# Bounds checks on the GpSimd indirect gathers and scatters of the routed expert lists

A Trainium2 kernel in raw Bass, reviewed for correctness before it was run.

## The reference

~~~python
import numpy as np
import jax
import jax.numpy as jnp
def _softmax(x, axis=-1):
    return jax.nn.softmax(x, axis=axis)
def _gelu(x):
    return jax.nn.gelu(x, approximate=True)
def _silu(x):
    return jax.nn.silu(x)
def _sigmoid(x):
    return jax.nn.sigmoid(x)
def _layernorm(x, axis=-1, eps=1e-05):
    m = jnp.mean(x, axis=axis, keepdims=True)
    v = jnp.var(x, axis=axis, keepdims=True)
    return (x - m) / jnp.sqrt(v + eps)
def _scatter_add(tgt, idx, src, axis=0):
    return tgt.at[idx].add(src)
def _segment_sum(src, seg, n):
    return jax.ops.segment_sum(src, seg, n)
kernel_name = 'mk_macaron_d1_jaxref_r8_708acc'
def setup_inputs(seed: int=0):
    np.random.seed(seed)
    _w = jnp.asarray
    def _L0_attn_setup():
        import jax, jax.numpy as jnp
        import numpy as np
        HIDDEN = 128
        BATCH = 4
        SEQ = 256
        def _dense(key, din, dout):
            kw, _ = jax.random.split(key)
            W = jax.random.normal(kw, (din, dout), dtype=jnp.float32) * 0.02
            b = jnp.zeros((dout,), dtype=jnp.float32)
            return (W, b)
        def _forward(x, Wg, bg, Wi, bi, A, Bp, Cp, Dp, gamma, beta, Wfg, bfg, Wfu, bfu, Wfd, bfd, Wo, bo):
            B, T, D = x.shape
            silu = jax.nn.silu
            gate = silu(x @ Wg + bg)
            u = gate * (x @ Wi + bi)
            t = jnp.arange(T, dtype=jnp.float32)[:, None]
            kernel = Bp * jnp.power(A[None, :], t)
            fft_len = 1 << int(np.ceil(np.log2(2 * T - 1)))
            Uf = jnp.fft.rfft(u, n=fft_len, axis=1)
            Kf = jnp.fft.rfft(kernel, n=fft_len, axis=0)
            y = jnp.fft.irfft(Uf * Kf[None], n=fft_len, axis=1)[:, :T, :]
            y = Cp * y + Dp * u
            mu = jnp.mean(y, axis=-1, keepdims=True)
            var = jnp.mean(jnp.square(y - mu), axis=-1, keepdims=True)
            y = (y - mu) * jax.lax.rsqrt(var + 0.001) * gamma + beta
            y = silu(y @ Wfg + bfg) * (y @ Wfu + bfu) @ Wfd + bfd
            return y @ Wo + bo
        key = jax.random.key(seed)
        ks = jax.random.split(key, 12)
        D = HIDDEN
        x = jax.random.normal(ks[0], (BATCH, SEQ, D), dtype=jnp.float32)
        Wg, bg = _dense(ks[1], D, D)
        Wi, bi = _dense(ks[2], D, D)
        A = -0.5 + 0.1 * jax.random.normal(ks[3], (D,), dtype=jnp.float32)
        Bp = 0.05 * jax.random.normal(ks[4], (D,), dtype=jnp.float32)
        Cp = 0.05 * jax.random.normal(ks[5], (D,), dtype=jnp.float32)
        Dp = jnp.zeros((D,), dtype=jnp.float32)
        gamma = jnp.ones((D,), dtype=jnp.float32)
        beta = jnp.zeros((D,), dtype=jnp.float32)
        Wfg, bfg = _dense(ks[6], D, D)
        Wfu, bfu = _dense(ks[7], D, D)
        Wfd, bfd = _dense(ks[8], D, D)
        Wo, bo = _dense(ks[9], D, D)
        return {'x': x, 'Wg': Wg, 'bg': bg, 'Wi': Wi, 'bi': bi, 'A': A, 'Bp': Bp, 'Cp': Cp, 'Dp': Dp, 'gamma': gamma, 'beta': beta, 'Wfg': Wfg, 'bfg': bfg, 'Wfu': Wfu, 'bfu': bfu, 'Wfd': Wfd, 'bfd': bfd, 'Wo': Wo, 'bo': bo}
    _L0_attn_in = _L0_attn_setup()
    def _L0_ffn_setup():
        import jax, jax.numpy as jnp
        import numpy as np
        D = 128
        H = 512
        E = 12
        K = 3
        B, S = (1, 256)
        key = jax.random.key(seed)
        ks = jax.random.split(key, 6)
        scale = 0.02
        x = jax.random.normal(ks[0], (B, S, D), dtype=jnp.float32)
        Wg = jax.random.normal(ks[1], (D, E), dtype=jnp.float32) * scale
        Wup = jax.random.normal(ks[2], (E, D, H), dtype=jnp.float32) * scale
        bup = jax.random.normal(ks[3], (E, H), dtype=jnp.float32) * scale
        Wdown = jax.random.normal(ks[4], (E, H, D), dtype=jnp.float32) * scale
        bdown = jax.random.normal(ks[5], (E, D), dtype=jnp.float32) * scale
        return {'x': x, 'Wg': Wg, 'Wup': Wup, 'bup': bup, 'Wdown': Wdown, 'bdown': bdown}
    _L0_ffn_in = _L0_ffn_setup()
    _d = {'L0_attn_x': _L0_attn_in['x'], 'L0_attn_Wg': _L0_attn_in['Wg'], 'L0_attn_bg': _L0_attn_in['bg'], 'L0_attn_Wi': _L0_attn_in['Wi'], 'L0_attn_bi': _L0_attn_in['bi'], 'L0_attn_A': _L0_attn_in['A'], 'L0_attn_Bp': _L0_attn_in['Bp'], 'L0_attn_Cp': _L0_attn_in['Cp'], 'L0_attn_Dp': _L0_attn_in['Dp'], 'L0_attn_gamma': _L0_attn_in['gamma'], 'L0_attn_beta': _L0_attn_in['beta'], 'L0_attn_Wfg': _L0_attn_in['Wfg'], 'L0_attn_bfg': _L0_attn_in['bfg'], 'L0_attn_Wfu': _L0_attn_in['Wfu'], 'L0_attn_bfu': _L0_attn_in['bfu'], 'L0_attn_Wfd': _L0_attn_in['Wfd'], 'L0_attn_bfd': _L0_attn_in['bfd'], 'L0_attn_Wo': _L0_attn_in['Wo'], 'L0_attn_bo': _L0_attn_in['bo'], 'L0_ffn_Wg': _L0_ffn_in['Wg'], 'L0_ffn_Wup': _L0_ffn_in['Wup'], 'L0_ffn_bup': _L0_ffn_in['bup'], 'L0_ffn_Wdown': _L0_ffn_in['Wdown'], 'L0_ffn_bdown': _L0_ffn_in['bdown']}
    _x0 = _d['L0_attn_x']
    _d['L0_attn_x'] = jax.random.normal(jax.random.fold_in(jax.random.key(seed), 1), (8, 512, 128), dtype=_x0.dtype)
    del _x0
    return _d
def reference(L0_attn_x, L0_attn_Wg, L0_attn_bg, L0_attn_Wi, L0_attn_bi, L0_attn_A, L0_attn_Bp, L0_attn_Cp, L0_attn_Dp, L0_attn_gamma, L0_attn_beta, L0_attn_Wfg, L0_attn_bfg, L0_attn_Wfu, L0_attn_bfu, L0_attn_Wfd, L0_attn_bfd, L0_attn_Wo, L0_attn_bo, L0_ffn_Wg, L0_ffn_Wup, L0_ffn_bup, L0_ffn_Wdown, L0_ffn_bdown):
    def _L0_attn_ref(x, Wg, bg, Wi, bi, A, Bp, Cp, Dp, gamma, beta, Wfg, bfg, Wfu, bfu, Wfd, bfd, Wo, bo):
        import jax, jax.numpy as jnp
        import numpy as np
        HIDDEN = 128
        BATCH = 4
        SEQ = 256
        def _dense(key, din, dout):
            kw, _ = jax.random.split(key)
            W = jax.random.normal(kw, (din, dout), dtype=jnp.float32) * 0.02
            b = jnp.zeros((dout,), dtype=jnp.float32)
            return (W, b)
        def _forward(x, Wg, bg, Wi, bi, A, Bp, Cp, Dp, gamma, beta, Wfg, bfg, Wfu, bfu, Wfd, bfd, Wo, bo):
            B, T, D = x.shape
            silu = jax.nn.silu
            gate = silu(x @ Wg + bg)
            u = gate * (x @ Wi + bi)
            t = jnp.arange(T, dtype=jnp.float32)[:, None]
            kernel = Bp * jnp.power(A[None, :], t)
            fft_len = 1 << int(np.ceil(np.log2(2 * T - 1)))
            Uf = jnp.fft.rfft(u, n=fft_len, axis=1)
            Kf = jnp.fft.rfft(kernel, n=fft_len, axis=0)
            y = jnp.fft.irfft(Uf * Kf[None], n=fft_len, axis=1)[:, :T, :]
            y = Cp * y + Dp * u
            mu = jnp.mean(y, axis=-1, keepdims=True)
            var = jnp.mean(jnp.square(y - mu), axis=-1, keepdims=True)
            y = (y - mu) * jax.lax.rsqrt(var + 0.001) * gamma + beta
            y = silu(y @ Wfg + bfg) * (y @ Wfu + bfu) @ Wfd + bfd
            return y @ Wo + bo
        return _forward(x, Wg, bg, Wi, bi, A, Bp, Cp, Dp, gamma, beta, Wfg, bfg, Wfu, bfu, Wfd, bfd, Wo, bo)
    def _L0_ffn_ref(x, Wg, Wup, bup, Wdown, bdown):
        import jax, jax.numpy as jnp
        import numpy as np
        D = 128
        H = 512
        E = 12
        K = 3
        B, S = (1, 256)
        gate_logits = jnp.einsum('bsd,de->bse', x, Wg)
        topw, sel = jax.lax.top_k(gate_logits, K)
        topw = jax.nn.softmax(topw.astype(jnp.float32), axis=-1).astype(x.dtype)
        cw = jnp.einsum('bsk,bske->bse', topw, jax.nn.one_hot(sel, E, dtype=x.dtype))
        h = jax.nn.gelu(jnp.einsum('bsd,edh->ebsh', x, Wup) + bup[:, None, None, :], approximate=False)
        y = jnp.einsum('ebsh,ehd->ebsd', h, Wdown) + bdown[:, None, None, :]
        return jnp.einsum('bse,ebsd->bsd', cw, y)
    x = L0_attn_x
    x = x + 0.5 * _L0_ffn_ref(_layernorm(x, axis=-1), L0_ffn_Wg, L0_ffn_Wup, L0_ffn_bup, L0_ffn_Wdown, L0_ffn_bdown)
    x = x + _L0_attn_ref(_layernorm(x, axis=-1), L0_attn_Wg, L0_attn_bg, L0_attn_Wi, L0_attn_bi, L0_attn_A, L0_attn_Bp, L0_attn_Cp, L0_attn_Dp, L0_attn_gamma, L0_attn_beta, L0_attn_Wfg, L0_attn_bfg, L0_attn_Wfu, L0_attn_bfu, L0_attn_Wfd, L0_attn_bfd, L0_attn_Wo, L0_attn_bo)
    x = x + 0.5 * _L0_ffn_ref(_layernorm(x, axis=-1), L0_ffn_Wg, L0_ffn_Wup, L0_ffn_bup, L0_ffn_Wdown, L0_ffn_bdown)
    return x
_drawn_inputs = setup_inputs
def setup_inputs(seed=0):
    import zlib
    import numpy as np
    out = dict(_drawn_inputs(seed))
    spreads = {'L0_attn_bg': (0.0, 0.1),
     'L0_attn_bi': (0.0, 0.1),
     'L0_attn_Dp': (0.0, 0.1),
     'L0_attn_gamma': (1.0, 0.2),
     'L0_attn_beta': (0.0, 0.1),
     'L0_attn_bfg': (0.0, 0.1),
     'L0_attn_bfu': (0.0, 0.1),
     'L0_attn_bfd': (0.0, 0.1),
     'L0_attn_bo': (0.0, 0.1)}
    factors = {}
    for name, (base, spread) in spreads.items():
        noise = np.random.default_rng([zlib.crc32(name.encode()), seed]).standard_normal(out[name].shape)
        drawn = base * np.exp(spread * noise) if base else spread * noise
        out[name] = jnp.asarray(drawn.astype(out[name].dtype))
    for name, factor in factors.items():
        out[name] = (out[name] * factor).astype(out[name].dtype)
    return out
~~~

## The kernel before

This version passed the check below.

Parts that the change does not touch are left out, as marked.

~~~python
from contextlib import ExitStack
import concourse.bass as bass
from concourse import mybir
F32 = mybir.dt.float32
BF16 = mybir.dt.bfloat16
F16 = mybir.dt.float16
U32 = mybir.dt.uint32
I32 = mybir.dt.int32
ALU = mybir.AluOpType
ACT = mybir.ActivationFunctionType
AX = mybir.AxisListType
P = 128
D = 128
HID = 512
C = HID // P
E = 12
EX = E + 1
K = 3
T = 4096
NTT = T // P
NS = NTT // 4
NPH = 4
SEQS = ((0, 1, 2, 3), (4, 5, 6, 7), (0, 1, 2), (3, 4, 5, 6, 7))
AT = tuple(4 * s[0] for s in SEQS)
NT = tuple(4 * len(s) for s in SEQS)
FULL = K * NT[0] + E
NTL = (FULL, K * NTT + E - 1 - FULL) + tuple((K * n * P + E * (P - 1)) // P for n in NT[2:])
NG = tuple((n + 3) // 4 for n in NTL)
TILE0 = tuple(sum(NTL[:n]) for n in range(NPH))
GROUP0 = tuple(sum(NG[:n]) for n in range(NPH))
MT, ML = max(NT), max(NTL)
HS = 3
FRONT = (HS, 3, 2, 3)
GA = tuple(-((E * (P - 1) - (K * (AT[1] * (n == 1) + 4 * f) - FULL * (n == 1)) * P) // P) // 4 for n, f in enumerate(FRONT))
NA = tuple(4 * g for g in GA)
GM = -((E * (P - 1) - K * NT[0] * P) // P) // 4
NM = 4 * GM
NF, NB = 4 * HS, NT[0] - 4 * HS
CAP = MT * P + P
ROWS = E * CAP + P
DXW = D + 4
DX = (D, D, D, DXW)
YROWS = (NTL[0] * P, (NTL[0] - NM + NTL[1]) * P, NTL[2] * P)
OUTSIDE = 1.0e5
NW = 3
NXL = 3
NYS = 4
NROW = 7
NR = 4
ZERO = NTT * P // 2
BEYOND = 16384.0
RSQRT_SEED = float(0x5F3759DF)
R2, R1, R0 = 0.375145406, -3.335914569, 5.001549558
COUNTS = "worked out on the chip from counts of at most a list's tokens"
TILES = [(n, k) for n in range(NPH) for k in range(NTL[n])]
GROUPS = [(n, g) for n in range(NPH) for g in range(NG[n])]
NI = len(TILES)
NSC = 8
# ... lines 59 to 65 left out
FIRST = [("P", "WC", 0), ("PA", "TF", 0), ("PA", "TF", 1), ("P", "L", 0), ("PA", "TF", 2), ("P", "L", 1), ("P", "L", 2),
         ("PA", "B", 0), ("A", "N", 0), ("A", "N", 1), ("A", "N", 2), ("PA", "TF", 3), ("P", "KA", 0),
         ("A", "KA", 0), ("A", "RS", 0), ("A", "GL", 0), ("P", "IA", 0), ("P", "L", 3)]
SECOND = [("P", "KB", 0, 1), ("V", "R3", 0, 1), ("A", "N", 3, 2), ("V", "R4", 0, 2), ("V", "R5", 0, 2), ("V", "R6", 0, 3),
          ("V", "R7", 0, 3), ("V", "R7", 1, 3), ("V", "R7", 2, 3), ("V", "R7", 3, 3), ("V", "R8", 3, 4), ("P", "IB", 0, 6), ("V", "R9", 0, 7), ("V", "R10", 0, 7),
          ("V", "R11", 0, 12)]
THIRD = [("V", "ST", 4, 4), ("V", "ST", 5, 5), ("V", "ST", 6, 6), ("V", "ST", 7, 7), ("V", "RT", 0, 8),
# ... lines 73 to 81 left out
BIAS = [("V", "B3", 36), ("PA", "W0", 36), ("PAV", "W1", 38), ("S", "W1", 40)]
AHEAD = 4 * NXL
def scattered_by(g):
    if g < NM - 1:
        return max(0, 2 * (g - NM + 9))
    return 18 + max(0, (g - NM - 2) // 2)
SCATTERED = tuple(scattered_by(k + AHEAD) for k in range(NTL[0] - AHEAD))
CHAIN = [
# ... lines 90 to 113 left out
POOL = (("Y", 0), ("Y", 1), ("Y", 2), ("Y", 3), ("K", 0), ("K", 1), ("K", 2), ("Y", 4), ("Y", 5), ("Y", 6), ("Y", 7),
        ("K", 3), ("K", 4), ("K", 5), ("K", 6), ("K", 7))
TABLES_A = [("V", "A0", 0), ("V", "A1", 1), ("V", "A2", 2)]
TABLES_B = [("V", "Z0", 0), ("A", "Z", 1), ("V", "Z1", 1), ("V", "Z2", 2), ("V", "Z2'", 3), ("V", "Z3", 3), ("V", "Y0", 4), ("V", "Y1", 5),
            ("V", "Y2", 6), ("V", "Y3", 7)]
TABLES_AT = {2: (TILE0[1] + 38, TILE0[1] + 44), 3: (TILE0[1] + 87, TILE0[1] + 99)}
FETCHED = tuple(min(K * NT[2], 12 + k // 2) if k > 1 else 0 for k in range(NTL[3]))
LEFT = (K * (NT[3] - 4) * P + E * (P - 1)) // P
FINAL_AT = tuple(next(k + 8 for k in range(NTL[3]) if FETCHED[k] >= K * (t + 1)) for t in range(NT[2]))
# ... lines 123 to 148 left out
SLOTS = schedule()
RING = {"WC": 1, "B": 1, "T": 1, "L": 1, "K": 1, "KA": 1, "KB": 1, "IA": 1, "IB": 1, "KC": 1, "IC": 1, "A1": 1, "A2": 2, "A3": 1, "A4": 1,
        "A5": 2, "A7": 1, "W0": 1, "W1": 1}
DRAIN = {("KB", 0): "VR4", ("IB", 0): "VR9", ("KC", 0): "VQ3", ("IC", 0): "VQ10", ("T", 0): "AT", ("L", 0): "VL", ("K", 0): "VK", ("A1", 0): "AA1",
         ("A2", 0): "AA2", ("A2", 1): "VC1", ("A3", 0): "AA3", ("A4", 0): "AA4", ("A5", 0): "AA5", ("A5", 1): "VU5",
         ("A7", 0): "VA7"}
PLACE = {(x,) + step: i for x in "AV" for i in range(NI) for step in SLOTS[x][i]}
# ... lines 156 to 215 left out
USED, LAST = ring()
AIR = 6
# ... lines 218 to 241 left out
NTH = pool_dmas()
BY_PE = ((3, 0, 4), (5, 0, 4), (7, 0, 2))
# ... lines 244 to 250 left out
def macaron_kernel(nc, a, out):
    with ExitStack() as ctx:
        def sb(name, shape, dt=F32):
            return ctx.enter_context(nc.sbuf_tensor(name, shape, dt))
        def sem(name):
            return ctx.enter_context(nc.semaphore(name))
        psum = [ctx.enter_context(nc.psum_tensor(f"ps{i}", [P, 512], F32)) for i in range(8)]
        HB, YB = psum[0:2], psum[2:4]
        xs = [None] + [nc.dram_tensor(f"xs{n}", [ROWS, DX[n]], F32, kind="Internal").ap() for n in range(1, NPH)]
        xna = nc.dram_tensor("xna", [1 + ZERO, D], F32, kind="Internal").ap()
        xnb = nc.dram_tensor("xnb", [1 + ZERO, D], F32, kind="Internal").ap()
        xnc = nc.dram_tensor("xnc", [1 + T, D], F32, kind="Internal").ap()
        ys = [nc.dram_tensor(f"ys{n}", [YROWS[n], D], F32, kind="Internal").ap() for n in range(NPH - 1)]
        yk = nc.dram_tensor("yk", [K * NT[3] * P, D], F32, kind="Internal").ap()
        WU, WD = sb("WU", [P, C, E * D]), sb("WD", [P, E, HID])
        WT = [sb(f"WT{i}", [P, C, D]) for i in range(NW)]
        BU = sb("BU", [P, E * C])
        BD = sb("BD", [P, E * D])
        X = sb("X", [P, NTT, D])
        XN = sb("XN", [P, NTT, DXW])
# ... lines 271 to 277 left out
        LT = sb("LT", [P, P], BF16)
# ... lines 279 to 289 left out
        V, IX, WHO = sb("V", [P, NTT, 8]), sb("IX", [P, NTT, 8], U32), sb("WHO", [P, NTT, K])
# ... lines 291 to 297 left out
        MK, SL = sb("MK", [P, NTT, E]), sb("SL", [P, NTT, E])
# ... lines 299 to 307 left out
        PI, PM = sb("PI", [P, NTT, K], I32), sb("PM", [P, NTT, K], I32)
        PF, TF = sb("PF", [P, NTT, K]), sb("TF", [P, NTT, K])
        SG = sb("SG", [P, NTL[0]], U32)
# ... lines 311 to 319 left out
        OH = OHf[:, 0:NR * K * 4 * E].rearrange("p (q k t e) -> p q k t e", k=K, t=4, e=E)
        M = [sb(f"M{c}", [P, E, 4], BF16) for c in range(NR)]
# ... lines 322 to 325 left out
        SY = [sb(f"SY{n}", [P, len(SEQS[n]), K, 4], U32) for n in range(NPH - 1)]
# ... lines 327 to 330 left out
        WK = sb("WK", [P, NTT, K])
        SX = [None] + [sb(f"SX{n}", [P, K, NT[n]], U32) for n in range(1, NPH)]
        RC = [None, None] + [sb(f"RC{n}", [P, 2, E]) for n in range(2, NPH)]
# ... lines 334 to 341 left out
        EF = [None] + [sb(f"EF{n}", [P, NTL[n]]) for n in range(1, NPH)]
        eB, eD, eW, eR = ([sb(f"{x}{n}", [1, NTL[n]], U32) for n in range(NPH)] for x in ("eB", "eD", "eW", "eR"))
        eP = [None] + [sb(f"eP{n}", [1, E], U32) for n in range(1, NPH)]
        xl = [sb(f"xl{i}", [P, 4, DXW]) for i in range(NXL)]
        xT = [sb(f"xT{i}", [P, 512]) for i in range(2)]
        hT = [sb(f"hT{i}", [P, HID]) for i in range(3)]
# ... lines 348 to 350 left out
        YG = sb("YG", [P, 16, K, D])
        WY = WD[:, :, :].rearrange("p e n -> p (e n)").rearrange("p (t k d) -> p t k d", k=K, d=D)
        YL = [YG[:, 12:16]] + [YG[:, 4 * q:4 * q + 4] for q in range(3)] + [WY[:, 0:4]]
        PO = YG[:, :, :, :].rearrange("p t k d -> p (t k d)").bitcast(F16).rearrange("p (t k r) -> p t k r", k=K, r=P)
        TE = [b[:, :].bitcast(F16)[:, 0:4 * K * NA[0]].rearrange("p (t k i) -> p t k i", k=K, i=NA[0])
# ... lines 356 to 367 left out
        s_x1 = [sem(f"s_x1{j}") for j in range(4)]
        s_air = [sem(f"s_air{j}") for j in range(AIR)]
        s_xp0, s_xh0 = sem("s_xp0"), sem("s_xh0")
        s_pad = [None] + [sem(f"s_pad{n}") for n in range(1, NPH)]
        s_wup, s_wt0 = sem("s_wup"), sem("s_wt0")
        s_xl = [sem(f"s_xl{i}") for i in range(NXL)]
        s_xp, s_xh, s_row, s_up, s_h, s_dn, s_Y = (sem(n) for n in (
            "s_xp", "s_xh", "s_row", "s_up", "s_h", "s_dn", "s_Y"))
# ... lines 376 to 396 left out
        def landing(j):
            return s_air[j % AIR], 16 * (j // AIR + 1)
        def landings(js):
            return [landing(max(j for j in js if j % AIR == r)) for r in sorted({j % AIR for j in js})]
        def through(j):
            return landings(range(max(0, j - AIR + 1), j + 1))
        def landed(m):
            n, g = GROUPS[m]
            if n == 0:
                return landings([NTH["x", k] for k in range(4 * g, 4 * g + size(n, g))])
            return [(s_xl[m % NXL], 16 * sum(size(*GROUPS[x]) for x in range(NG[0], m + 1)
                                             if x % NXL == m % NXL and GROUPS[x][1]))]
        def first_landed(n, x):
            return (s_x1[x], 16 * n) if n else landing(NTH["x", x])
# ... lines 411 to 433 left out
        def _(e):
# ... lines 435 to 453 left out
            e.wait_ge(s_cst, 1)
            for to, signal in ((xna, s_xna), (xnb, s_xnb), (xnc, s_xnc)):
                e.dma_start(to[ZERO:ZERO + 1, :], pad[0:1, 0:D]).then_inc(signal, 16)
            e.dma_start(xna[NF * P:ZERO, :].rearrange("(t p) d -> p t d", p=P),
                        pad[:, 0:D].rearrange("p (o d) -> p o d", o=1).to_broadcast([P, ZERO // P - NF, D])).then_inc(s_xna, 16)
            for n in range(1, NPH):
                e.dma_start(xs[n][E * CAP:ROWS, :], pad[:, 0:DX[n]]).then_inc(s_pad[n], 16)
            def spread_rows(to, s, b, signal):
                at = 4 * P * s + (1 if s >= 4 else 0)
                e.dma_start(to[at:at + 4 * P * (b - s), :].rearrange("(t p) d -> p t d", p=P),
                            XN[:, 4 * s:4 * b, 0:D]).then_inc(signal, 16)
            for q in range(HS):
                e.wait_ge(s_xn, q + 1)
                spread_rows(xna, q, q + 1, s_xna)
            def load_rows(m):
                n, g = GROUPS[m]
# ... lines 470 to 474 left out
                if g == GA[n]:
                    for w in scattered(n, len(SEQS[n])):
                        e.wait_ge(*w)
                    e.wait_ge(s_pad[n], 16 * (1 + E))
                e.wait_ge(s_xp, m - NXL + 1)
                if n == 3 and g >= NXL:
                    e.wait_ge(s_row, g - NXL + 1)
                for j in range(size(n, g)):
                    e.dma_start(xl[m % NXL][:, j, 0:DX[n]], xs[n][bass.ds(at[j], P), :]
                                ).then_inc(s_xl[m % NXL] if g else s_x1[j], 16)
            def pads(n, x):
                if x % 2 == 0:
                    e.wait_ge(s_ep, n)
                    _, at = nc.values_load_multi_w_load_instructions(
                        eP[n][0:1, 2 * x:2 * x + 4], engines=(e.engine,), min_val=0, max_val=E * CAP - P,
                        skip_runtime_bounds_check_because=COUNTS)
                    for j in range(4):
                        pad_at[j] = at[j]
                for j in (0, 1):
                    e.dma_start(xs[n][bass.ds(pad_at[2 * (x % 2) + j], P), :], pad[:, 0:DX[n]]).then_inc(s_pad[n], 16)
            def bias3():
                for n in range(3):
# ... lines 497 to 513 left out
            for i, (n, k) in enumerate(TILES):
                if i == 4:
                    e.wait_ge(s_xn, 4)
                    spread_rows(xnb, 0, 4, s_xnb)
                    spread_rows(xnc, 0, 4, s_xnc)
                if i == 14:
                    e.wait_ge(s_xn, NS)
                    spread_rows(xnc, 4, 8, s_xnc)
                for step in SLOTS["S"][i]:
                    if step[0] == "W1":
# ... lines 524 to 541 left out
            store(2)
            e.wait_ge(s_cb[3], 2)
            for w in through(NTH["k", LEFT - 1]):
                e.wait_ge(*w)
            for q in range(4):
                load_y(q)
            e.wait_ge(s_dn, NI)
            for m in range(len(GROUPS) - NYS, len(GROUPS)):
                for w in stored(m):
                    e.wait_ge(*w)
            load_y(4)
            e.wait_ge(s_fe, 1)
            store(3)
            e.wait_ge(s_fin, 4)
            store(4)
            e.wait_ge(s_fe, 2)
            store(5)
            e.wait_ge(s_fin, 5)
            store(6)
            e.wait_ge(s_fe, 3)
            store(7, 0, 2)
            e.wait_ge(s_fin, 6)
            store(7, 2, 4)
            e.wait_ge(s_out, 16 * (NS + 1))
        @block.gpsimd
        def _(e):
            po = Tick(s_pool)
            po.on(e.memset(ident[:], 0.0))
            e.wait_ge(s_pool, po.n)
            e.affine_select(out=ident[:], in_=ident[:], compare_op=ALU.not_equal, fill=1.0, base=0, pattern=[[-1, P]],
                            channel_multiplier=1).then_inc(s_id, 1)
            e.iota(ioei[:], [[1, EX]], base=0, channel_multiplier=0)
            e.iota(capi[:], [[CAP, EX]], base=0, channel_multiplier=0)
            e.iota(ioci[:], [[P, NTT]], base=0, channel_multiplier=0)
            e.iota(iotli[:], [[1, ML]], base=0, channel_multiplier=0)
            e.iota(iotpi[:], [[P, NTL[0]]], base=0, channel_multiplier=0)
            e.iota(iopi[:], [[1, P]], base=0, channel_multiplier=0)
            e.iota(ytki[:], [[K, NT[3]]], base=0, channel_multiplier=K * NT[3])
            e.iota(toki[:], [[P, NTT]], base=-ZERO, channel_multiplier=1).then_inc(s_iota, 1)
            po.on(e.memset(LT[:], 1.0))
            e.wait_ge(s_pool, po.n)
            po.on(e.affine_select(out=LT[:], in_=LT[:], compare_op=ALU.is_gt, fill=0.0, base=0, pattern=[[1, P]],
                                  channel_multiplier=-1))
            e.wait_ge(s_pool, po.n)
            e.memset(ones[:], 1.0).then_inc(s_lt, 1)
            a_top, x_top, row_top, k_top = (e.to_reg(n) for n in (ZERO, T, E * CAP - 1, K * NT[3] * P - 1))
            y_top = [e.to_reg(n - 1) for n in YROWS]
            def gather_x(k):
                m = k // 4
                if k == NA[0]:
                    e.wait_ge(s_xnb, 32)
                    e.wait_ge(s_sg, 2)
                if k == NM:
                    e.wait_ge(s_xnc, 48)
                    e.wait_ge(s_sg, 3)
                if m >= NXL:
                    e.wait_ge(s_xp, m - NXL + 1)
                j = NTH["x", k]
                if j >= AIR:
                    e.wait_ge(*landing(j - AIR))
                e.indirect_dma_start(
                    xl[m % NXL][:, k % 4, 0:D], None, xna if k < NA[0] else xnb if k < NM else xnc, bass.IndirectOffsetOnAxis(SG[:, k:k + 1], 0),
                    bounds_check=a_top if k < NM else x_top, oob_is_err=False).then_inc(s_air[j % AIR], 16)
            def scatter_x(s, p, x):
                n, q = listed(s, p)
                t, k = 4 * q + x // K, x % K
                if x == 0:
                    e.wait_ge(s_xn, rank(s, p))
                    e.wait_ge(s_sx, s + 2 if p else 1)
                j = NTH["s", n, 4 * K * q + x]
                e.wait_ge(*landing(j - AIR))
                e.indirect_dma_start(
                    xs[n], bass.IndirectOffsetOnAxis(SX[n][:, k, t:t + 1], 0), XN[:, AT[n] + t, 0:DX[n]], None,
                    bounds_check=row_top, oob_is_err=False).then_inc(s_air[j % AIR], 16)
            def gather_y(n, t, k):
                s = SEQS[n][t // 4]
                if t == 0 and k == 0:
                    e.wait_ge(s_sy, n + 1)
                    for m in range(GROUP0[n + 1] - NYS, GROUP0[n + 1]):
                        for w in stored(m):
                            e.wait_ge(*w)
                before = 2 if n == 2 else s // 4
                if before and t % 4 == 0 and k == 0:
                    e.wait_ge(s_cb[s % 4], before)
                j = NTH["y", n, K * t + k]
                e.wait_ge(*landing(j - AIR))
                e.indirect_dma_start(
                    YG[:, (AT[n] + t) % 16, k, :], None, ys[n],
                    bass.IndirectOffsetOnAxis(SY[n][:, t // 4, k, t % 4:t % 4 + 1], 0),
                    bounds_check=y_top[n], oob_is_err=False).then_inc(s_air[j % AIR], 16)
            def scatter_y(k):
                n, g = 3, k // 4
                e.wait_ge(s_Y, TILE0[n] + k + 1)
                e.wait_ge(s_row, g + 1)
                j = NTH["k", k]
                e.wait_ge(*landing(j - AIR))
                e.indirect_dma_start(
                    yk, bass.IndirectOffsetOnAxis(row[g % NROW][:, k % 4:k % 4 + 1], 0),
                    Ys[(GROUP0[n] + g) % NYS][:, k % 4, :], None,
                    bounds_check=k_top, oob_is_err=False).then_inc(s_air[j % AIR], 16)
            e.wait_ge(s_xna, 16 * (HS + 2))
            e.wait_ge(s_sg, 1)
            for k in range(AHEAD):
                gather_x(k)
            done = 0
            for k in range(NTL[0] - AHEAD):
                gather_x(k + AHEAD)
                while done < SCATTERED[k]:
                    scatter_x(SEQS[1][done // (4 * K)], 0, done % (4 * K))
                    done += 1
            while done < K * NT[1]:
                scatter_x(SEQS[1][done // (4 * K)], 0, done % (4 * K))
                done += 1
            for kind, s in POOL:
                if kind == "K":
                    for x in range(4 * K):
                        scatter_x(s, 1, x)
                else:
                    n, q = listed(s, 0)
                    for t in range(4 * q, 4 * q + 4):
                        for k in range(K):
                            gather_y(n, t, k)
            got = 0
            for x in range(NTL[3]):
                while got < FETCHED[x]:
                    gather_y(2, got // K, got % K)
                    got += 1
                scatter_y(x)
        @block.tensor
        def _(e):
            wd_at = {}
            def bank(step, u=0):
                b, before = USED[step][u]
                if before:
                    e.wait_ge(*drained(before))
# ... lines 677 to 681 left out
            def side(step):
                kind, s, p = step
                q, r, c = s % NR, rank(s, p), s + 1
                xrq = [XN[:, 4 * s + j, 0:D] for j in range(4)]
                if kind == "T":
                    e.wait_ge(*((s_X, c) if p else (s_x[s], 16)))
# ... lines 688 to 705 left out
                elif kind in ("KA", "KB", "KC"):
# ... lines 707 to 711 left out
                    e.matmul(ct[:, E:t * E].rearrange("p (t e) -> p t e", e=E), ones[:],
                             mc[:, :, 0:t - 1].rearrange("p e t -> p t e"), start=False, stop=True, skip_group_check=True)
                    if kind == "KC":
                        e.matmul(ct[:, (t + 1) * E:(t + 2) * E], ones[:], mc[:, :, 4 * FRONT[1] - 1], start=True, stop=True,
# ... lines 716 to 718 left out
                elif kind in ("IA", "IB", "IC"):
                    inv = bank(step)
                    a, b, tiles, before = {"IA": (0, NA[0], NF, 0), "IB": (NA[0], NM, NT[0], HS),
                                           "IC": (NM, NTL[0], NTT, HS + 4)}[kind]
                    for t in range(tiles):
                        e.wait_ge(s_ot, before + t // 4 + 1)
# ... lines 725 to 729 left out
                elif kind == "K":
# ... lines 731 to 734 left out
                    e.matmul(ct[:, E:4 * E].rearrange("p (t e) -> p t e", e=E), ones[:],
                             MC[q][:, :, 0:3].rearrange("p e t -> p t e"), start=False, stop=True, skip_group_check=True)
                    e.matmul(ct[:, 4 * E:5 * E], ones[:], MC[q][:, :, 3], start=True, stop=True,
                             skip_group_check=True).then_inc(s_ct, 1)
# ... lines 739 to 764 left out
                elif kind == "A7":
# ... lines 766 to 771 left out
                    for j in range(4):
                        i = e.matmul(po[:, j * P:(j + 1) * P], tg[q][:, j * P:(j + 1) * P], wfo[:],
                                     start=False, stop=True, skip_group_check=True)
                    i.then_inc(s_p7, 1)
            def turn_x(m):
# ... lines 777 to 780 left out
                for j in range(size(n, g)):
                    i = e.transpose(ps[:, j * P:(j + 1) * P], xl[m % NXL][:, j, 0:D], ident[:])
                i.then_inc(s_xp, 1)
                e.wait_ge(*tables_of(n, g))
                for j, v in enumerate(table(e, eW, n, g, HID * (E - 1))):
                    wd_at[(m, j)] = v
            def turn_first(n, x):
                m, j = GROUP0[n] + x // 4, x % 4
                ps = bank(("X", m, j))
                e.wait_ge(*(first_landed(n, x)))
                e.transpose(ps[:, 0:P], xl[m % NXL][:, j, 0:D], ident[:]).then_inc(s_xp0 if j < 3 else s_xp, 1)
                if j == 0:
                    e.wait_ge(*tables_of(n, 0))
# ... lines 794 to 809 left out
            def down(i):
# ... lines 811 to 817 left out
                for c in range(C):
                    x = e.matmul(YB[i % 2][:, 0:D], hT[i % 3][:, c * P:(c + 1) * P], WDf[:, bass.ds(r + c * P, P)],
                                 start=(c == 0), stop=(c == C - 1))
                x.then_inc(s_dn, 1)
# ... lines 822 to 842 left out
            for x, (s, a0, b0) in enumerate(BY_PE):
                ps = psum[4 + x][:, 0:(b0 - a0) * D]
                e.wait_ge(*drained(LAST[x]))
                e.matmul(ps, ident[:], X[:, 4 * s + a0:4 * s + b0, :].rearrange("p t d -> p (t d)"), start=True, stop=False)
                for k in range(K):
                    e.wait_ge(s_fs, K * x + k + 1)
                    i = e.matmul(ps.rearrange("p (t d) -> p t d", d=D), ident[:], YL[s - 3][:, a0:b0, k, :],
                                 start=False, stop=(k == K - 1))
                i.then_inc(s_fp, 1)
        @block.scalar
        def _(e):
# ... lines 854 to 859 left out
            def weight(i):
                n, k = TILES[i]
                if i >= NW:
                    e.wait_ge(s_up, i - NW + 1)
                e.activation(WT[i % NW][:], WU[:, :, bass.ds(wu_at.pop((GROUP0[n] + k // 4, k % 4)), D)], ACT.Copy
                             ).then_inc(s_wt0, 1)
            def side(step):
                kind, s, p = step
                q, r, c = s % NR, rank(s, p), s + 1
                xrq = [XN[:, 4 * s + j, 0:D] for j in range(4)]
                ps = [psum[b] for b, _ in USED.get(step, [])]
                if kind == "B":
# ... lines 872 to 966 left out
            def gelu(i):
# ... lines 968 to 972 left out
                for c in range(C):
                    x = e.activation(hT[i % 3][:, c * P:(c + 1) * P], HB[i % 2][:, c * P:(c + 1) * P], ACT.Gelu,
                                     bias=BU[:, bass.ds(b + c, 1)])
                x.then_inc(s_h, 1)
            for q in (1, 3):
# ... lines 978 to 1032 left out
        def _(e):
# ... lines 1034 to 1074 left out
            def combine2(s, a):
                n, t = listed(s, 0)[0], 4 * s + a
                for w in gathered(n, [t - AT[n], t + 1 - AT[n]]):
                    e.wait_ge(*w)
                for k in range(K):
# ... lines 1080 to 1092 left out
            def side(step):
# ... lines 1094 to 1109 left out
                elif kind == "L":
# ... lines 1111 to 1131 left out
                    if s in SEQS[3]:
                        e.tensor_copy(XN[:, 4 * s:4 * s + 4, D:D + K], ix[:, :, 0:K])
                elif kind == "K":
                    ct = ps[0]
# ... lines 1136 to 1150 left out
                    e.wait_ge(s_dv, dv.n)
                    e.tensor_copy(SX[n][:, :, 4 * x:4 * x + 4], SLF4[:, q]).then_inc(s_sx, 1)
                elif kind in ("G0", "G2"):
                    combine2(s, int(kind[1]))
# ... lines 1155 to 1216 left out
            def tables(kind, n):
# ... lines 1218 to 1230 left out
                elif kind == "A1":
                    experts(n, enda, 0, NA[n])
                elif kind == "A2":
                    steps(n, 0, NA[n])
                    entries(n, 0, NA[n])
                    e.tensor_scalar(eR[n][:, 0:NA[n]], RR[:, 0:NA[n]], dlta[0:1, 0:1], float(E * CAP), ALU.subtract,
                                    ALU.min).then_inc(s_taba, 1)
                elif kind == "Z0":
                    last = RC[n][:, (len(SEQS[n]) - 1) % 2, :]
                    logits(n)
                    dv.on(e.tensor_tensor(cnt[:, 0:E], last, cap[:, 0:E], ALU.subtract))
                    dv.on(e.tensor_scalar(rem[:], basa[:], -1.0, float(NA[n]), ALU.mult, ALU.add))
                    e.wait_ge(s_dv, dv.n)
                    e.tensor_copy(eP[n][:], last[0:1, :]).then_inc(s_ep, 1)
# ... lines 1245 to 1250 left out
                    e.wait_ge(s_dv, dv.n)
                    dv.on(e.tensor_tensor_scan(end[:], one[:], rem[:], float(NA[n]), ALU.mult, ALU.add))
                    e.wait_ge(s_dv, dv.n)
                    dv.on(e.tensor_tensor(base[:], end[:], nte[:], ALU.subtract))
# ... lines 1255 to 1258 left out
                elif kind == "Z1":
                    experts(n, end, NA[n], NTL[n])
                elif kind == "Z2":
                    steps(n, NA[n], NTL[n])
                elif kind == "Z2'":
                    if n == 3:
                        experts_left(n, NA[n], NTL[n])
                elif kind == "Z3":
                    entries(n, NA[n], NTL[n])
                    e.tensor_scalar(eR[n][:, NA[n]:NTL[n]], RR[:, NA[n]:NTL[n]], dlt[0:1, 0:1], float(E * CAP),
                                    ALU.subtract, ALU.min).then_inc(s_tab, 1)
                elif kind == "Y0":
                    if n == 2:
                        dv.on(e.tensor_scalar(basc[:], basa[:, 0:E], float(NA[n]), None, ALU.min))
                        dv.on(e.tensor_tensor(thr[:], capt[:], don[:, 0:E], ALU.add))
                        e.wait_ge(s_dv, dv.n - 1)
# ... lines 1275 to 1285 left out
                elif kind == "Y3":
                    if n == 2:
# ... lines 1288 to 1291 left out
                        e.wait_ge(s_dv, dv.n)
                        e.tensor_tensor(SY[n][:], SLD4[:], SLH4[:], ALU.add).then_inc(s_sy, 1)
                    weights(n)
            def last_sequence(n):
# ... lines 1296 to 1301 left out
                e.wait_ge(s_dv, dv.n)
                dv.on(e.tensor_tensor_scan(end[:], one[:], rem[:], float(NA[n]), ALU.mult, ALU.add))
                dv.on(e.tensor_tensor_scan(endL[:], one[:], remL[:], 0.0, ALU.mult, ALU.add))
                e.wait_ge(s_dv, dv.n)
# ... lines 1306 to 1461 left out
            def first():
# ... lines 1463 to 1503 left out
                for q in range(HS):
                    tile_hot(q, 0, NA[0])
                row_hot(NSC, NF)
                e.wait_ge(s_inv, 1)
                e.tensor_scalar(SG[:, 0:NA[0]], psum[USED[("IA", 0, 0)][0][0]][:, 0:NA[0]], float(ZERO), None, ALU.add
                                ).then_inc(s_sg, 1)
                first_table(enda, 0, NA[0])
                chosen(HS)
                e.wait_ge(s_m, HS + 1)
# ... lines 1513 to 1517 left out
            def second(kind, s):
                if kind == "R3":
# ... lines 1520 to 1522 left out
                    dv.on(e.tensor_tensor(c4[:], ct[:, NB * E:(NB + 1) * E], c3[:], ALU.add))
                    dv.on(e.tensor_scalar(rem[:], basa[:], -1.0, float(NA[0]), ALU.mult, ALU.add))
                    e.wait_ge(s_dv, dv.n)
                    dv.on(e.tensor_scalar(cnt[:, 0:E], c4[:], -float(P - 1), None, ALU.add))
# ... lines 1527 to 1530 left out
                    e.wait_ge(s_dv, dv.n)
                    dv.on(e.tensor_tensor_scan(endB[:], one[:], remB[:], float(NA[0]), ALU.mult, ALU.add))
                    dv.on(e.tensor_scalar(lim1[:], don1[:, 0:E], float(P), None, ALU.mult))
                    dv.on(e.tensor_scalar(limw[:], wB[:, 0:E], float(P), None, ALU.mult))
# ... lines 1535 to 1559 left out
                elif kind == "R7":
                    tile_hot(s, NA[0], NM)
                elif kind == "R8":
                    row_hot(4 * s, 4 * s + 4)
                elif kind == "R9":
                    e.wait_ge(s_inv, 2)
                    e.tensor_scalar(SG[:, NA[0]:NM], psum[USED[("IB", 0, 0)][0][0]][:, 0:NM - NA[0]], float(ZERO), None, ALU.add
                                    ).then_inc(s_sg, 1)
                elif kind == "R10":
                    first_table(endB, NA[0], NM)
                elif kind == "R11":
                    weights(0)
# ... lines 1572 to 1574 left out
                elif kind == "Q3":
# ... lines 1576 to 1586 left out
                    spots(a, NTT)
                    e.tensor_copy(SX[1][:].rearrange("p k t -> p t k"), PS[:, a:]).then_inc(s_sx, 1)
                elif kind == "Q4":
                    e.wait_ge(s_dv, dv.n)
# ... lines 1591 to 1593 left out
                    dv.on(e.tensor_tensor(donC[:, 0:E], wB[:, 0:E], mixed[:], ALU.add))
                    dv.on(e.tensor_scalar(rem[:], rem[:], -1.0, float(NM), ALU.mult, ALU.add))
                    e.wait_ge(s_dv, dv.n)
                    dv.on(e.scalar_tensor_tensor(don2[:], rem[:], 0.0, remB[:], ALU.max, ALU.min))
# ... lines 1598 to 1605 left out
                    e.wait_ge(s_dv, dv.n)
                    dv.on(e.tensor_tensor_scan(endC[:], one[:], remC[:], float(NM), ALU.mult, ALU.add))
                    dv.on(e.tensor_tensor_scan(endW[:], one[:], remW[:], 0.0, ALU.mult, ALU.add))
                    e.wait_ge(s_dv, dv.n)
# ... lines 1610 to 1616 left out
                    e.wait_ge(s_dv, dv.n)
                    dv.on(e.tensor_scalar(rem[:], rem[:], -1.0, float(NTL[0] + NA[1]), ALU.mult, ALU.add))
                    dv.on(e.tensor_tensor(step3[:], basC[:, 0:E], basW[:, 0:E], ALU.subtract))
                    dv.on(e.tensor_tensor(step2[:], basB[:, 0:E], basC[:, 0:E], ALU.subtract))
# ... lines 1621 to 1627 left out
                    e.wait_ge(s_dv, dv.n)
                    dv.on(e.tensor_tensor_scan(endR[:], one[:], rem[:], float(NTL[0] + NA[1]), ALU.mult, ALU.add))
                    e.wait_ge(s_dv, dv.n)
                    dv.on(e.tensor_tensor(basR[:], endR[:], nte[:], ALU.subtract))
# ... lines 1632 to 1664 left out
                elif kind == "Q7":
                    parts(NTT)
                    e.tensor_copy(SY[0][:].rearrange("p q k j -> p q j k"),
                                  PS[:, 0:NT[0]].rearrange("p (q j) k -> p q j k", j=4)).then_inc(s_sy, 1)
                    e.tensor_scalar(SY[1][:].rearrange("p q k j -> p q j k"),
                                    PS[:, NT[0]:].rearrange("p (q j) k -> p q j k", j=4), -float(NM * P), None, ALU.add
                                    ).then_inc(s_sy, 1)
                elif kind == "Q8":
                    tile_hot(s, NM, NTL[0])
                elif kind == "Q10":
                    e.wait_ge(s_inv, 3)
                    e.tensor_scalar(SG[:, NM:], psum[USED[("IC", 0, 0)][0][0]][:, 0:NTL[0] - NM], float(ZERO), None, ALU.add
                                    ).then_inc(s_sg, 1)
                elif kind == "Q11":
                    first_table(endC, NM, NTL[0], endW)
                elif kind == "Q12":
                    logits(1)
# ... lines 1682 to 1698 left out
            def logits(n):
                a, t = AT[n], NT[n]
                dv.on(e.tensor_tensor(dV[:, 0:t], V[:, a:a + t, 0:K], V[:, a:a + t, 0:1].to_broadcast([P, t, K]), ALU.subtract))
                e.wait_ge(s_dv, dv.n)
                e.tensor_tensor(dV[:, 0:t], dV[:, 0:t], nr[:, a:a + t].rearrange("p (t o) -> p t o", o=1).to_broadcast([P, t, K]),
                                ALU.mult).then_inc(s_dV, 1)
            def weights(n):
                a, t = AT[n], NT[n]
                e.wait_ge(s_eV, n + 1)
                dv.on(e.tensor_reduce(sV[:, 0:t], eV[:, 0:t], AX.X, ALU.add))
# ... lines 1709 to 1720 left out
            def rows(m):
                n, g = GROUPS[m]
                k = size(n, g)
                if n == 3:
# ... lines 1725 to 1730 left out
                    dv.on(e.tensor_tensor(
                        eq[:, 0:k, :], xl[m % NXL][:, 0:k, D + 1:D + K],
                        EF[n][:, 4 * g:4 * g + k].rearrange("p (j o) -> p j o", o=1).to_broadcast([P, k, 2]), ALU.is_equal))
                    e.wait_ge(s_dv, dv.n)
                    dv.on(e.scalar_tensor_tensor(dk[:, 0:k], eq[:, 0:k, 1], 2.0, eq[:, 0:k, 0], ALU.mult, ALU.add))
                    e.wait_ge(s_dv, dv.n)
                    if g >= NROW:
                        for w in stored(m - NROW):
                            e.wait_ge(*w)
                    e.tensor_tensor(row[g % NROW][:, 0:k], dk[:, 0:k], xl[m % NXL][:, 0:k, DXW - 1], ALU.add
                                    ).then_inc(s_row, 1)
            def bias_down(i):
# ... lines 1743 to 1745 left out
                if k % 4 == 0 and m >= NYS:
                    for w in stored(m - NYS):
                        e.wait_ge(*w)
                e.tensor_tensor(Ys[m % NYS][:, k % 4, :], YB[i % 2][:, 0:D], BD[:, bass.ds(bd_at.pop((m, k % 4)), D)],
                                ALU.add).then_inc(s_Y, 1)
            e.memset(avg[:], 1.0 / P).then_inc(s_wc, 1)
# ... lines 1752 to 1766 left out
            e.wait_ge(s_iota, 1)
            e.tensor_copy(XN[:, AT[3]:AT[3] + NT[3], DXW - 1], ytki[:])
            e.tensor_copy(ioe[:], ioei[:])
            e.tensor_copy(cap[:], capi[:])
# ... lines 1771 to 1808 left out
_ATTN = ["Wg", "bg", "Wi", "bi", "A", "Bp", "Cp", "Dp", "gamma", "beta", "Wfg", "bfg", "Wfu", "bfu", "Wfd", "bfd",
         "Wo", "bo"]
_INS = ["L0_attn_x"] + [f"L0_attn_{n}" for n in _ATTN] + [f"L0_ffn_{n}" for n in ("Wg", "Wup", "bup", "Wdown", "bdown")]
def kernel(**inputs):
# ... lines 1813 to 1818 left out
    for name in _INS:
# ... lines 1820 to 1822 left out
        args[key] = nc.dram_tensor(f"in_{name}_dram", x.shape, _mybir.dt.from_np(x.dtype), kind="ExternalInput").ap()
    out = nc.dram_tensor("out_0_dram", (8, 512, 128), _mybir.dt.float32, kind="ExternalOutput").ap()
# ... lines 1825 to 1828 left out
~~~

## The change

The kernel routes tokens to experts with indirect DMAs issued from the GpSimd queue. This version drops the bounds-check operand and its limit registers from the three transfers whose indices are computed to lie inside their tables: the gather of normalised rows, the scatter into expert lists 1 to 3 and the gather of expert outputs. The scatter of the last phase's outputs keeps its check, because its padding rows are sent past the end of `yk`. The aim is less work per indirect DMA on the queue that issues them.

~~~diff
--- before.py
+++ after.py
@@ -583,10 +583,9 @@
             po.on(e.affine_select(out=LT[:], in_=LT[:], compare_op=ALU.is_gt, fill=0.0, base=0, pattern=[[1, P]],
                                   channel_multiplier=-1))
             e.wait_ge(s_pool, po.n)
             e.memset(ones[:], 1.0).then_inc(s_lt, 1)
-            a_top, x_top, row_top, k_top = (e.to_reg(n) for n in (ZERO, T, E * CAP - 1, K * NT[3] * P - 1))
-            y_top = [e.to_reg(n - 1) for n in YROWS]
+            k_top = e.to_reg(K * NT[3] * P - 1)
             def gather_x(k):
                 m = k // 4
                 if k == NA[0]:
                     e.wait_ge(s_xnb, 32)
@@ -599,10 +598,10 @@
                 j = NTH["x", k]
                 if j >= AIR:
                     e.wait_ge(*landing(j - AIR))
                 e.indirect_dma_start(
-                    xl[m % NXL][:, k % 4, 0:D], None, xna if k < NA[0] else xnb if k < NM else xnc, bass.IndirectOffsetOnAxis(SG[:, k:k + 1], 0),
-                    bounds_check=a_top if k < NM else x_top, oob_is_err=False).then_inc(s_air[j % AIR], 16)
+                    xl[m % NXL][:, k % 4, 0:D], None, xna if k < NA[0] else xnb if k < NM else xnc, bass.IndirectOffsetOnAxis(SG[:, k:k + 1], 0)
+                    ).then_inc(s_air[j % AIR], 16)
             def scatter_x(s, p, x):
                 n, q = listed(s, p)
                 t, k = 4 * q + x // K, x % K
                 if x == 0:
@@ -610,10 +609,9 @@
                     e.wait_ge(s_sx, s + 2 if p else 1)
                 j = NTH["s", n, 4 * K * q + x]
                 e.wait_ge(*landing(j - AIR))
                 e.indirect_dma_start(
-                    xs[n], bass.IndirectOffsetOnAxis(SX[n][:, k, t:t + 1], 0), XN[:, AT[n] + t, 0:DX[n]], None,
-                    bounds_check=row_top, oob_is_err=False).then_inc(s_air[j % AIR], 16)
+                    xs[n], bass.IndirectOffsetOnAxis(SX[n][:, k, t:t + 1], 0), XN[:, AT[n] + t, 0:DX[n]], None).then_inc(s_air[j % AIR], 16)
             def gather_y(n, t, k):
                 s = SEQS[n][t // 4]
                 if t == 0 and k == 0:
                     e.wait_ge(s_sy, n + 1)
@@ -626,10 +624,9 @@
                 j = NTH["y", n, K * t + k]
                 e.wait_ge(*landing(j - AIR))
                 e.indirect_dma_start(
                     YG[:, (AT[n] + t) % 16, k, :], None, ys[n],
-                    bass.IndirectOffsetOnAxis(SY[n][:, t // 4, k, t % 4:t % 4 + 1], 0),
-                    bounds_check=y_top[n], oob_is_err=False).then_inc(s_air[j % AIR], 16)
+                    bass.IndirectOffsetOnAxis(SY[n][:, t // 4, k, t % 4:t % 4 + 1], 0)).then_inc(s_air[j % AIR], 16)
             def scatter_y(k):
                 n, g = 3, k // 4
                 e.wait_ge(s_Y, TILE0[n] + k + 1)
                 e.wait_ge(s_row, g + 1)
~~~

## The check

The check is the build for the chip, then a run in the instruction-level simulator with its race detector on. The run must end, and the outputs must be finite and agree with the reference within bounds. The ways it can end:

A. it passes
B. a data race: two accesses to the same memory (SBUF, PSUM or DRAM) that nothing orders, a PSUM bank conflict among them
C. a semaphore race: a wait that different increments can meet, or an increment or clear that is not ordered with a wait and can change what the wait sees
D. deadlock or hang: instructions wait on each other for ever, whether the build finds the cycle, the simulator stops, or the run times out
E. NaN or inf turns up in an output or on the way
F. wrong values: finite, but they differ from the reference by more than the check allows
G. a read of memory that was never written or still holds another tile's data, or an access out of bounds
H. the build refuses the kernel: no space, an operand or instruction that the hardware rules do not allow, or a check of the builder such as low-precision accumulation
I. the chip stops the program with an error

## The review, before the run

The change touches no wait, increment, buffer or trip count. Every edited transfer keeps its `.then_inc(s_air[j % AIR], 16)`, and its `landing(j - AIR)` wait where it had one. Semaphore counts and slot reuse in `xl`, `YG` and `xs` therefore stay as in the passing version. The only question is whether some index used to lie past its limit and be dropped silently by `oob_is_err=False`.

**Constants.** P=128, NTT=32, NT=(16,16,12,20), ZERO=2048. FULL=60, so NTL=(60,47,47,71). NA[0]=24 and NM=36. CAP=21·128=2688, E·CAP=32256 and ROWS=32384.

**gather_x.** `SG` is an inverse-permutation result in PSUM plus `float(ZERO)`.
- `toki` has base −2048, and a list slot that no token claims sums to 0. It becomes row 2048, which is the pad row written by `to[ZERO:ZERO + 1, :]`. Padding is therefore a real row and not a skipped one.
- First-half tokens give 0..2047. The second half is stored one row later (`1 if s >= 4`), so the largest index is 4096.
- `xna` and `xnb` have 2049 rows and `xnc` has 4097. The old limits ZERO and T were exactly the last rows.
- Skipped rows would also have left `xl` unwritten on its first lap and shown NaN, yet the earlier version passed.
- Integers up to 2048 in magnitude are exact in the F16 one-hot views, so no index drifts.

**Source rows written.** `xna` waits for 16·(HS+2)=80, which is five DMAs: pad row, filler and three spreads. `xnb` waits for 32 (two DMAs) and `xnc` for 48 (three). All rows are present.

**scatter_x, lists 2 and 3.** `SLF4` is an expert base plus a rank. A token picks an expert at most once, so a rank is below 20·128=2560, which is under CAP.

**scatter_x, list 1.** This place deserves the least trust. Some second-half pairs are computed in list 0's tail tiles, so an author might mark them for skipping.
- The order of the code speaks against it. `SX[1]` is written in Q3 from `spots(a, NTT)`, while `donC` and `don2`, which say what list 0 takes, appear only in Q4.
- `SCATTERED` schedules 18 scatters before `gather_x(NM)`, which waits for `s_sg` 3 from Q10.
- All second-half pairs then appear to be scattered, and the tables begin reading past the finished ones.
- A second-half rank is at most 2047, below 2688. The body of `spots` is not shown, so this is inference.

**gather_y.**
- `SY[0]` covers first-half pairs, all within list 0's 60 tiles, because 48·128+12·127 pairs fill at most 59.
- `SY[1]` subtracts NM·P. The first 36 tiles can be filled from first-half full tiles (at least 37 exist), so the result is not negative. The top is (60−36+47)·128, exactly YROWS[1].
- `SY[2]` stays within 47 tiles.
- `BEYOND` (16384) is too small to push an `xs` index reliably past 32255, so it does not look like a skip mark for `xs`.

**scatter_y.** It needs its check. Pad rows apparently carry `OUTSIDE`=1e5 in the last column, past k_top=7679. The check and `k_top` remain.

**Remaining names.** `a_top`, `x_top`, `row_top` and `y_top` have no remaining use in the shown code. The indirect DMA is documented without a bounds argument, so the build should accept the call.

**Races.** Pads and early list loads already run beside scatters on disjoint rows of `xs`. A whole-tensor view of a scatter would have been flagged before. The addresses written do not change if every index was in range.

**Numerics.** No arithmetic changes.

Chances: A 0.81, B 0.04, C 0.01, D 0.01, E 0.01, F 0.03, G 0.06, H 0.02, I 0.01.

Forecast: A

## The result

The version passed the check. It also gave the right result on a Trainium2 chip.

## Why

The edit removes `bounds_check` and `oob_is_err` from three transfers, and the registers that held their limits. Each still ends in `.then_inc(s_air[j % AIR], 16)`, and the waits in front of it are untouched. Ordering and slot reuse are therefore those of the version that passed before. The result depends on whether any index used to exceed its limit and be dropped quietly.

**Gather of normalised rows.** An unclaimed list slot is given a real row.
- `toki` is built with `base=-ZERO`, and `SG` adds `float(ZERO)`. A slot that sums to 0 becomes row 2048, which `to[ZERO:ZERO + 1, :]` fills with padding.
- The tables have 1+2048, 1+2048 and 1+4096 rows. The removed limits `a_top`=2048 and `x_top`=4096 were exactly their last rows.
- The rows are present before they are read. `xna` is awaited to 16·(3+2)=80, which is pad row, filler and three spreads. `xnb` is awaited to 32 (pad row and one spread) and `xnc` to 48 (pad row and two spreads).
- A table sized without its pad row would have broken this. With a limit of 2047 to match, the check would have dropped index 2048 (not run).

**Scatter into lists 1 to 3.** Each expert owns CAP=2688 rows, and 12·2688=32256.
- List 3 has 20 token tiles, so a rank is below 2560. A list-1 rank is below 16·128=2048.
- In one DMA, `SX[n][:, k, t:t + 1]` covers 128 different tokens at one choice `k`. Tokens of the same expert need different ranks, so destinations should not repeat.
- A sentinel past `row_top` for pairs that list 0 already serves could have broken this, because without the check one inside `xs[1]` would write on the pad rows from `E * CAP` on. The passing run speaks against a sentinel outside `xs[1]` on the inputs used.

**Gather of expert outputs.**
- First-half pairs occupy at most (6144+12·127)//128=59 tiles, inside the 60 of `YROWS[0]`.
- `SY[1]` subtracts `float(NM * P)`. First-half tokens fill at least 37 full tiles and NM is 36, and `gather_x` reads the tiles below NM from `xna` and `xnb`, which hold only first-half rows and padding. Second-half pairs therefore lie at or past tile 36 and the result is not negative. The end of the range is 71·128=9088, equal to `YROWS[1]`.
- Starting the `ys[1]` window one group of four tiles too late could have made some differences negative (not run).

**The check that stays.** `scatter_y` keeps `bounds_check=k_top`. Real tokens reach 127·60+19·3+2=7679, exactly K·NT[3]·P−1. Every list row gets an index, padding included, and `OUTSIDE = 1.0e5` lies far past that. Dropping this check too would have left nothing to discard the padding rows, whose index lies outside `yk` (not run; the line that puts `OUTSIDE` into the pad is left out).

**Not settled.** The bodies of `spots`, `parts` and the inverse matmuls are left out, so the index arithmetic is partly inferred. The runs cover the inputs used. No run with a more lopsided routing is shown, and none records the largest index of each transfer. Whether the edit saves time is not shown either.

## On a chip

A simulator pass leaves open what the DMA engines do with an index that other inputs might push out of range; the Trainium skill's page "Debugging Trainium Hangs" lists a DMA to an invalid address as a cause of an abort and a hang. For this version the right result on a Trainium2 chip shows no abort and no visible damage for the inputs run there, and nothing shown covers other inputs.

## The review in hindsight

The forecast A was right. The deciding step was to ask, transfer by transfer, whether padding is a real row or a skipped one: "Padding is therefore a real row and not a skipped one" for `gather_x`, and "It needs its check" for `scatter_y`. The count of 18 scatters before `gather_x(NM)` also holds: at k=23, `scattered_by(35)` gives 18, and `gather_x(36)` comes next.

Two supports were weaker than they read. "Skipped rows would also have left `xl` unwritten on its first lap and shown NaN" covers only the first AHEAD=12 tiles. A skipped row later would leave stale finite data, which might never reach an output. "Integers up to 2048 in magnitude are exact in the F16 one-hot views" assumes that token numbers pass through those views, and no printed line shows it. For `gather_x`, the pad row and the table sizes carried the conclusion without either step.

## What to carry to other kernels

Before dropping a bounds check from an indirect DMA, find out whether the check is a guard that never fires or the mechanism that discards padding. For each transfer, write down the index that a padding slot carries and the smallest and largest index that a real token can carry under any routing, and compare them with the table's row count. Keep the check where padding is meant to fall outside, as `scatter_y` does. Where padding points at a real row, confirm that the row is written and awaited before the first gather.
